# A change to a kernel

A Trainium2 kernel in raw Bass. Each change is traced through the code before it is run; then its result is given, and at the end why.

## The kernel

This version passes the check below. Parts that the changes do not touch are left out, as marked.

~~~python
from contextlib import ExitStack
import concourse.bass as bass
from concourse import mybir
F32 = mybir.dt.float32
F32R = mybir.dt.float32r
U32 = mybir.dt.uint32
ALU = mybir.AluOpType
ACT = mybir.ActivationFunctionType
AX_X = mybir.AxisListType.X
P = 128
BANK = 512
LN_EPS = 1e-5
# ... lines 13 to 16 left out
        self.B, self.N, self.D = x.shape
        self.M, self.C = ctx.shape[1], ctx.shape[2]
        self.TT = self.N // P
        self.T = self.B * self.TT
        self.DC = self.D // P
        self.CC = self.C // P
        self.H = 16
# ... lines 24 to 32 left out
class Norm:
# ... lines 34 to 36 left out
    def statistics(self, dve, rows, eps):
# ... lines 38 to 52 left out
        for _ in range(self.STEPS):
            nc.vector.tensor_tensor(tmp, guess, guess, ALU.mult)
            dve.drain()
            nc.vector.tensor_tensor(tmp, tmp, half, ALU.mult)
            dve.drain()
            nc.vector.scalar_tensor_tensor(out=guess, in0=tmp, scalar=1.5, in1=guess, op0=ALU.add, op1=ALU.mult)
            dve.drain()
        self.rstd = guess
    def apply(self, out, row, t):
        return self.nc.vector.tensor_scalar(out, row, self.mv[:, t, 0:1], self.work[:, 1, t:t + 1],
                                            ALU.subtract, ALU.mult)
def layer0(nc, s, g, bank, wide, dram):
    T, H, DH, N, D = s.TT, s.H, s.DH0, s.N, s.D
    ST = 64
    M_ROW = 2 * DH
    LAST = slice(M_ROW + 1, M_ROW + 1 + DH)
    SLOTS = 3
    PAIRS, QUADS = H // 2, H // 4
    KT = s.KT0
    SCALE = float(DH) ** -0.5
    PT_RING = 6
    with ExitStack() as ctx:
        def sb(name, shape, dt=F32):
            return ctx.enter_context(nc.sbuf_tensor("l0_" + name, shape, dt))
        def sem(name):
            return ctx.enter_context(nc.semaphore(name))
        w_qkv = sb("w_qkv", [P, s.DC, 3 * D])
        w_proj = sb("w_proj", [P, s.DC, D])
        b_proj = sb("b_proj", [P, D])
        w_in = sb("w_in", [P, s.DC, P])
        w_out = sb("w_out", [P, D])
        b_out = sb("b_out", [P, D])
        b_in = sb("b_in", [P, 1])
        w1 = sb("w1", [P, 8])
        b1 = sb("b1", [P, 8])
        w2 = sb("w2", [P, 8])
        b2 = sb("b2", [P, 1])
# ... lines 90 to 95 stand in the diff
        qT = sb("qT", [P, SLOTS, 4, N], F32R)
        max_cols = sb("max_cols", [P, T, P])
        v_ones = sb("v_ones", [P, KT, H, 2 * DH])
        probs = sb("probs", [P, PT_RING, 2, N])
        pv = sb("pv", [P, N])
        o_tok = sb("o_tok", [P, T, H, DH])
        recip = sb("recip", [P, T, 4])
        oT = sb("oT", [P, s.DC, N])
        tile_max = sb("tile_max", [P, T, H, 2])
        units = sb("units", [P, 2, N])
        gated = sb("gated", [P, N])
        s_in = sb("s_in", [P, N])
        x_bias = sb("x_bias", [P, T, D])
        stats = sb("stats", [P, T, 6])
# ... lines 110 to 115 stand in the diff
            @block.sync
            def _(sp):
                sp.dma_start(w_qkv[:], dram["w_qkvT"].rearrange("(c p) n -> p c n", p=P)).then_inc(loaded, 16)
                sp.dma_start(w_proj[:], dram["w_projT"].rearrange("(c p) n -> p c n", p=P)).then_inc(loaded, 16)
                sp.dma_start(b_proj[:], dram["b_proj"].partition_broadcast(P)).then_inc(loaded, 16)
                for half in range(2):
                    sp.dma_start(w_in[:, :, half * s.FM:(half + 1) * s.FM],
                                 dram["w_in"].rearrange("(c p) n -> p c n", p=P)).then_inc(loaded, 16)
                    rows = slice(half * s.FM, (half + 1) * s.FM)
                    sp.dma_start(w_out[rows, :], dram["w_out"]).then_inc(loaded, 16)
                    sp.dma_start(b_in[rows, :], dram["b_in"].unsqueeze(1)).then_inc(loaded, 16)
                    for dst, src in ((w1, "w1"), (b1, "b1"), (w2, "w2")):
                        sp.dma_start(dst[rows, :], dram[src][:, 8 * half:8 * half + 8]).then_inc(loaded, 16)
                sp.dma_start(b2[0:s.FM, :], dram["b2"].unsqueeze(1)).then_inc(loaded, 16)
                sp.dma_start(b_out[:], dram["b_out"].partition_broadcast(P)).then_inc(loaded, 16)
                sp.wait_ge(loaded, 16 * 17)
            @block.gpsimd
            def _(pool):
                nc.gpsimd.memset(q_stack[:], 0.0)
                nc.gpsimd.memset(k_stack[:], 0.0)
                nc.gpsimd.memset(v_ones[:], 1.0)
                nc.gpsimd.memset(qT[:].bitcast(F32), 0.0)
                nc.gpsimd.memset(max_cols[:], 0.0)
                pool.drain()
# ... lines 140 to 150 stand in the diff
        xT_act = sem("l0_xT_act")
        xT_dve = sem("l0_xT_dve")
        qk_psum = sem("l0_qk_psum")
        v_psum = sem("l0_v_psum")
        qk_split = sem("l0_qk_split")
        v_copied = sem("l0_v_copied")
        split = sem("l0_split")
# ... lines 158 to 164 stand in the diff
        negmaxT = sem("l0_negmaxT")
        rows_act = sem("l0_rows_act")
        rows_dve = sem("l0_rows_dve")
        q_psum = sem("l0_q_psum")
        q_ready = sem("l0_q_ready")
        s_psum = sem("l0_s_psum")
        exp_done = sem("l0_exp_done")
        pv_done = sem("l0_pv_done")
# ... lines 173 to 175 left out
        bias_added = sem("l0_bias_added")
        oT_psum = sem("l0_oT_psum")
        oT_act = sem("l0_oT_act")
        oT_dve = sem("l0_oT_dve")
        proj_psum = sem("l0_proj_psum")
        resid = sem("l0_resid")
        xn2_ready = sem("l0_xn2_ready")
        xT2_psum = sem("l0_xT2_psum")
        xT2_act = sem("l0_xT2_act")
        xT2_dve = sem("l0_xT2_dve")
        sin_psum = sem("l0_sin_psum")
        sin_ready = sem("l0_sin_ready")
        unit_ready = sem("l0_unit_ready")
        unit_used = sem("l0_unit_used")
        ffn_psum = sem("l0_ffn_psum")
# ... lines 191 to 318 stand in the diff
            def max_bank(n):
                return FIRST_BANKS[n % len(FIRST_BANKS)] if n < 8 * T else 4 + n % 2
            STACK_AT = (3, 5)
            with nc.Block() as block:
                @block.tensor
                def _(pe):
                    def stack_queries(quad, c):
                        p = 2 * quad + c
                        if p >= 1:
                            pe.wait_ge(q_ready, b * PAIRS + p)
                        for t in range(T):
                            src = q_stack[:, t].rearrange("p h r -> p (h r)")
                            last = nc.tensor.transpose(bank(7)[:, t * P:(t + 1) * P],
                                                       src[:, p * P:(p + 1) * P], g["ident"][:])
                        last.then_inc(q_psum, 1)
                    def transpose_max(quad):
# ... lines 335 to 338 left out
                        for t in range(T):
                            last = nc.tensor.transpose(bank(7)[:, t * P:(t + 1) * P], max_cols[:, t, :], g["ident"][:])
                        last.then_inc(negmaxT, 1)
                    def max_scores(n):
# ... lines 343 to 347 left out
                        nc.tensor.matmul(bank(max_bank(n)), qT[:, (h // 4) % SLOTS, h % 4, t * P:(t + 1) * P],
                                         kT[:, h // 2, half * BANK:(half + 1) * BANK],
# ... lines 350 to 376 left out
                            last = nc.tensor.transpose(bank(7)[:, t * P:(t + 1) * P], pv[:, t * P:(t + 1) * P], g["ident"][:])
# ... lines 378 to 412 left out
                def _(act):
# ... lines 414 to 426 left out
                    def copy_values(quad):
# ... lines 428 to 430 left out
                        nc.scalar.activation(pv[:], bank(6), ACT.Copy).then_inc(pv_copied, 1)
# ... lines 432 to 434 left out
                    for quad in range(QUADS):
                        for u in range(2 * KT):
# ... lines 437 to 440 left out
                            nc.scalar.activation(probs[:, n % PT_RING], wide(2 * (n % 2)), ACT.Exp,
                                                 scale=SCALE).then_inc(exp_done, 1)
# ... lines 443 to 448 left out
                def _(dve):
                    def normalize(quad):
# ... lines 451 to 454 left out
                        for t in range(T):
                            last = nc.vector.tensor_tensor(o_tok[:, t, 4 * quad:4 * quad + 4, :], o[:, t, :, 0:DH],
                                                           recip[:, t, :].unsqueeze(2).to_broadcast([P, 4, DH]), ALU.mult)
                        last.then_inc(o_ready, 1)
                    for quad in range(QUADS):
# ... lines 460 to 465 left out
                                normalize(quad - 2)
                        dve.drain()
                        nc.vector.tensor_reduce(out=max_cols[:, :, 0:P:32].bitcast(F32R),
                                                in_=tile_max[:, :, 4 * quad:4 * quad + 4, :], axis=AX_X, op=ALU.max,
                                                negate=True).then_inc(negmax, 1)
                        dve.wait_ge(negmaxT, b * QUADS + quad + 1)
                        for i in range(2):
                            row = i * ST + M_ROW
# ... lines 474 to 562 stand in the diff
    KT = s.KT1
    SCALE = float(DH) ** -0.5
    RING = 8
    UNITS = 2 * (KT + 1)
    ident, x_resid, gates = g["ident"], g["x"], g["gates"]
    with ExitStack() as ctx:
        def sb(name, shape, dt=F32):
            return ctx.enter_context(nc.sbuf_tensor("l1_" + name, shape, dt))
        def sem(name):
            return ctx.enter_context(nc.semaphore(name))
# ... lines 573 to 579 left out
        w_null = sb("w_null", [P, s.DC, H])
        w_null_tmp = sb("w_null_tmp", [P, H, DH])
# ... lines 582 to 584 left out
        xn = sb("xn", [P, T, D])
        xT = sb("xT", [P, s.DC, N])
        v_sb = sb("v_sb", [P, KT, s.I1])
        s_null = sb("s_null", [P, T, H])
        q1 = sb("q1", [P, 2, 2, N], F32R)
        q2 = sb("q2", [P, 2, 2, N], F32R)
# ... lines 591 to 594 left out
        probs = sb("probs", [P, RING, N])
        null_p = sb("null_p", [1, 2, N])
        p_sum = sb("p_sum", [P, 2, N])
        ones = sb("ones", [P, DH])
        denom = sb("denom", [P, N])
        oT = sb("oT", [P, PAIRS, N])
# ... lines 601 to 603 left out
        x_bias = sb("x_bias", [P, T, D])
# ... lines 605 to 608 left out
        norm = Norm(nc, T, stats, mv, work)
# ... lines 610 to 618 left out
        ctx_ready = sem("l1_ctx_ready")
        xn_ready = sem("l1_xn_ready")
        xT_psum = sem("l1_xT_psum")
        xT_act = sem("l1_xT_act")
        xT_dve = sem("l1_xT_dve")
        v_psum = sem("l1_v_psum")
# ... lines 625 to 627 left out
        qk_psum = sem("l1_qk_psum")
# ... lines 629 to 645 left out
        def tokens(b):
            return x_resid[:, b * T:(b + 1) * T, :]
        with nc.Block() as block:
            @block.sync
            def _(sp):
                sp.dma_start(ctxT[:], dram["ctxT"][0].rearrange("(c p) n -> p c n", p=P)).then_inc(ctx_ready, 16)
                sp.dma_start(wv[:], dram["wkv"][:, s.I1:2 * s.I1].rearrange("(c p) n -> p c n", p=P)).then_inc(wv_loaded, 16)
                sp.dma_start(wq[:], dram["wq"].rearrange("(c p) n -> p c n", p=P)).then_inc(wqk_loaded, 16)
                sp.dma_start(wk[:], dram["wkv"][:, 0:s.I1].rearrange("(c p) n -> p c n", p=P)).then_inc(wqk_loaded, 16)
                sp.dma_start(null_k[:], dram["null_kv"][0].partition_broadcast(P)).then_inc(small_loaded, 16)
                sp.dma_start(null_col[0:DH, :], dram["null_kv"][0].unsqueeze(1)).then_inc(small_loaded, 16)
                sp.dma_start(null_col[DH:2 * DH, :], dram["null_kv"][0].unsqueeze(1)).then_inc(small_loaded, 16)
                sp.dma_start(null_v[:], dram["null_kv"][1:2, :]).then_inc(small_loaded, 16)
                sp.dma_start(ln_scale[:], dram["ln_scale"].partition_broadcast(P)).then_inc(small_loaded, 16)
                sp.dma_start(ln_bias[:], dram["ln_bias"].partition_broadcast(P)).then_inc(small_loaded, 16)
                sp.dma_start(wo[:], dram["wo"].rearrange("(c p) n -> p c n", p=P)).then_inc(wo_loaded, 16)
                for b in range(1, s.B):
                    sp.wait_ge(qk_psum, b * PAIRS)
                    sp.dma_start(ctxT[:], dram["ctxT"][b].rearrange("(c p) n -> p c n", p=P)).then_inc(ctx_ready, 16)
            @block.tensor
            def _(pe):
                def project(g, i):
# ... lines 668 to 673 left out
                    else:
# ... lines 675 to 677 left out
                        if c == s.CC - 1:
                            last.then_inc(qk_psum, 1)
# ... lines 680 to 753 left out
                def values(b, n):
                    kt, half = divmod(n, 2)
                    if n == 0:
                        pe.wait_ge(ctx_ready, 16 * (b + 1))
# ... lines 758 to 768 left out
                    last.then_inc(v_psum, 1)
                def transpose_tokens(b):
                    pe.wait_ge(xn_ready, (b + 1) * T)
                    if b >= 1:
                        pe.wait_ge(lo_done, b * PAIRS)
                    for c in range(s.DC):
# ... lines 775 to 777 left out
                        last.then_inc(xT_psum, 1)
# ... lines 779 to 793 left out
                for b in range(s.B + 1):
# ... lines 795 to 800 left out
                    if b < s.B:
                        pe.wait_ge(xT_act, b + 1)
                        pe.wait_ge(xT_dve, b + 1)
# ... lines 804 to 836 left out
            def _(act):
                def high_parts(g):
                    q, k, i = bank(6), bank(7), g % 2
                    copies = 0
                    for j in range(2):
                        rows = slice(j * DH, (j + 1) * DH)
                        for dst, src in ((q1[0:DH, i, j, :], q), (q1[DH:P, i, j, :], q),
                                         (k1[rows, i, j, :], k), (k2[0:DH, i, j, :], k)):
                            if copies == 0:
                                act.wait_ge(qk_psum, g + 1)
# ... lines 847 to 856 left out
                def keep_values(b, n):
                    act.wait_ge(v_psum, 2 * KT * b + n + 1)
                    if b >= 1:
                        act.wait_ge(pv_done, b * PAIRS * (KT + 1))
                    nc.scalar.activation(v_sb[:, n // 2, BANK:2 * BANK], bank(1), ACT.Copy).then_inc(v_act, 1)
# ... lines 862 to 893 left out
            def _(pool):
# ... lines 895 to 916 left out
                def end_batch(b):
                    x_b = tokens(b)
# ... lines 919 to 930 left out
            def _(dve):
# ... lines 932 to 957 left out
                def norm_tokens(b):
                    x_b = tokens(b)
                    dve.drain()
                    norm.statistics(dve, lambda t: x_b[:, t, :], LN_EPS)
                    for t in range(T):
                        norm.apply(xn[:, t, :], x_b[:, t, :], t).then_inc(xn_ready, 1)
                def keep_values(b, n):
                    dve.wait_ge(v_psum, 2 * KT * b + n + 1)
                    if b >= 1:
                        dve.wait_ge(pv_done, b * PAIRS * (KT + 1))
                    nc.vector.tensor_copy(v_sb[:, n // 2, 0:BANK], bank(0)).then_inc(v_dve, 1)
# ... lines 969 to 974 left out
                def add_output(b):
                    x_b = tokens(b)
# ... lines 977 to 1035 left out
def experts(nc, s, g, bank, dram, out):
    T, D, E, N, B = s.T, s.D, s.E, s.N, s.B
    TB = s.TT
    NB = T // TB
    TOP = 2
    ROWS = 256
# ... lines 1042 to 1045 left out
    PIECE = 2
    W_SLOTS = 8
# ... lines 1048 to 1052 left out
    with ExitStack() as ctx:
        def sb(name, shape, dt=F32):
            return ctx.enter_context(nc.sbuf_tensor("moe_" + name, shape, dt))
        def sem(name):
            return ctx.enter_context(nc.semaphore(name))
        w_router = sb("w_router", [P, s.DC, E])
        b_router = sb("b_router", [P, E])
        xn = sb("xn", [P, T, D])
# ... lines 1061 to 1064 left out
        before = sb("before", [P, E, E])
# ... lines 1066 to 1084 left out
        w2 = sb("w2", [P, W_SLOTS, PIECE, D])
# ... lines 1086 to 1088 left out
        norm = Norm(nc, TB, stats, mv, work)
# ... lines 1090 to 1092 left out
        xn_ready = sem("moe_xn_ready")
        xT_psum = sem("moe_xT_psum")
        xT_act = sem("moe_xT_act")
        xT_dve = sem("moe_xT_dve")
# ... lines 1097 to 1112 left out
                def _(sp):
                    sp.dma_start(w_router[:], dram["w_router"].rearrange("(c p) n -> p c n", p=P)).then_inc(loaded, 16)
                    sp.dma_start(b_router[:], dram["b_router"].partition_broadcast(P)).then_inc(loaded, 16)
                    sp.wait_ge(zeroed, 1)
                    sp.dma_start(xs_dram.rearrange("(n p) d -> p n d", p=P),
                                 zeros[:].unsqueeze(1).to_broadcast([P, TILES * HALVES, D])).then_inc(cleared, 16)
# ... lines 1119 to 1150 left out
                def _(act):
                    for b in range(NB):
                        act.wait_ge(xT_psum, 2 * b + 1)
                        nc.scalar.activation(xT[:, 0, b * N:(b + 1) * N], bank(2 * (b % 2)), ACT.Copy).then_inc(xT_act, 1)
# ... lines 1155 to 1253 left out
                def _(act):
                    act.wait_ge(tops, 1)
                    nc.scalar.activation(top[:, 3, :], top[:, 2, :], ACT.Exp).then_inc(exped, 1)
                    act.wait_ge(weights_ready, 1)
                    for t in range(T):
                        nc.scalar.activation(first_rows[:, t, :], xn[:, t, :], ACT.Copy,
                                             scale=weight[:, 0, t:t + 1]).then_inc(first_scaled, 1)
                @block.tensor
                def _(pe):
                    pe.wait_ge(either_ready, 1)
                    flat = either[:].rearrange("p t e -> p (t e)")
                    nc.tensor.matmul(bank(0)[:, 0:T * E], lower[:], flat, start=True, stop=True).then_inc(prefix_psum, 1)
                    nc.tensor.matmul(bank(1)[:, 0:T * E], ones[:], flat, start=True, stop=True).then_inc(prefix_psum, 1)
# ... lines 1267 to 1273 left out
        gate = sb("gate", [P, 3, ROWS])
# ... lines 1275 to 1330 left out
                def transposes(i):
                    pe.wait_ge(xs_ready[i % 2], 16 * (i // 2 + 1))
                    if i >= 1:
                        pe.wait_ge(xsT_ready, i)
                    for c in range(s.DC):
                        for h in range(HALVES):
                            last = nc.tensor.transpose(bank(7)[:, c * ROWS + h * P:c * ROWS + (h + 1) * P],
                                                       xs[:, i % 2, h, c * P:(c + 1) * P], g["ident"][:])
                    last.then_inc(xsT_psum, 1)
# ... lines 1340 to 1481 left out
            def _(pool):
                for t in range(T):
                    for k in range(TOP):
                        nc.gpsimd.indirect_dma_start(
                            out=rows[k][:, t, :], out_offset=None, in_=y_dram,
                            in_offset=bass.IndirectOffsetOnAxis(ap=slot_ids[:, k, t:t + 1], axis=0)).then_inc(gathered[t], 16)
            @block.vector
            def _(dve):
                for t in range(T):
                    dve.wait_ge(gathered[t], 16 * TOP)
                    nc.vector.tensor_tensor(first_rows[:, t, :], first_rows[:, t, :], xn[:, t, :], ALU.add)
                    dve.drain()
                    nc.vector.scalar_tensor_tensor(out=g["x"][:, t, :], in0=first_rows[:, t, :], scalar=g["gates"][:, 3:4],
                                                   in1=g["x"][:, t, :], op0=ALU.mult, op1=ALU.add).then_inc(fin, 1)
            @block.sync
            def _(sp):
                for b in range(B):
                    sp.wait_ge(fin, (b + 1) * TB)
                    sp.dma_start(out[b].rearrange("(t p) n -> p t n", p=P), g["x"][:, b * TB:(b + 1) * TB, :]).then_inc(stored, 16)
                sp.wait_ge(stored, 16 * B)
def flamingo(nc, dram, out):
    s = Shapes(dram["x"], dram["ctx"], dram["w_in"], dram["w_router"], dram["moe_w1"], dram["null_kv"], dram["wq"])
    with ExitStack() as ctx:
        def sb(name, shape, dt=F32):
            return ctx.enter_context(nc.sbuf_tensor(name, shape, dt))
        psum = ctx.enter_context(nc.psum_tensor("psum", [P, 8 * BANK], F32))
        def bank(i):
            return psum[:, i * BANK:(i + 1) * BANK]
        def wide(i):
            return psum[:, i * BANK:(i + 2) * BANK]
# ... lines 1512 to 1517 left out
            def _(sp):
                for i in range(2):
                    for j, name in enumerate(("g_xattn", "g_ffn")):
                        sp.dma_start(gates_raw[:, 2 * i + j:2 * i + j + 1],
                                     dram[name][i:i + 1].partition_broadcast(P)).then_inc(gates_loaded, 16)
                for b in range(s.B):
                    sp.dma_start(g["x"][:, b * s.TT:(b + 1) * s.TT, :],
                                 dram["x"][b].rearrange("(t p) n -> p t n", p=P)).then_inc(x_loaded, 16)
                sp.wait_ge(x_loaded, 16 * s.B)
            @block.gpsimd
            def _(pool):
                nc.gpsimd.memset(g["ident"][:], 0.0)
                pool.drain()
                nc.gpsimd.affine_select(out=g["ident"][:], in_=g["ident"][:], compare_op=ALU.not_equal, fill=1.0,
                                        base=0, pattern=[[-1, P]], channel_multiplier=1)
            @block.scalar
            def _(act):
                act.wait_ge(gates_loaded, 64)
                nc.scalar.activation(g["gates"][:], gates_raw[:], ACT.Tanh)
# ... lines 1537 to 1557 left out
    dram = {k[3:]: nc.dram_tensor(k, v.shape, mybir.dt.from_np(v.dtype), kind="ExternalInput").ap()
            for k, v in arrays.items()}
    out = nc.dram_tensor("out_x", a["x"].shape, F32, kind="ExternalOutput").ap()
    flamingo(nc, dram, out)
    result = run_bass_kernel_spmd(nc, [arrays], core_ids=[0])
    return result.results[0]["out_x"]
~~~

## The check

Each version is built for the chip and then run in the instruction-level simulator with its race detector on. The run must end, and the outputs must be finite and agree with the reference within bounds. A version can fail by a data race, a semaphore race, a deadlock, NaN or inf, wrong values, a read of memory that it has not written, or a refusal by the build. The simulator fills memory that was never written with NaN and refuses most reads of bytes that still belong to an earlier tile. The race detector takes semaphore waits and drains, with what follows from them, as order. Queue order serves between TensorE's matmuls and transposes, except in the row-tile case below; on another engine it does not order a compute instruction's write after an earlier compute instruction's read, whatever the distance. It also counts as data races, when nothing orders them, two engines on one PSUM bank and 32-partition quadrant, reads included; two matmuls from different row tiles of one tiling mode into one bank and quadrant; and two Pool instructions in which different Q7 cores both read or both write the same 16 partitions, the cores being counted from each operand's start partition. A wait on an engine's compute instruction covers its earlier compute instructions. Most reads of SBUF or PSUM bytes last written under another tensor's name are refused, padding included.

## Change 1, to the kernel above

~~~diff
--- before.py
+++ after.py
@@ -90,6 +90,8 @@
         ctx_sb = sb("ctx_sb", [P, T, 2 * D])
         xn = sb("xn", [P, T, D])
         xT = sb("xT", [P, s.DC, N])
+        ffn_xn = sb("ffn_xn", [P, T, D])
+        ffn_xT = sb("ffn_xT", [P, s.DC, N])
         q_stack = sb("q_stack", [P, T, H, ST])
         k_stack = sb("k_stack", [P, 2, H, ST])
         kT = sb("kT", [P, PAIRS, KT * P], F32R)
@@ -110,6 +112,7 @@
         mv = sb("mv", [P, T, 2])
         work = sb("work", [P, 4, T])
         norm = Norm(nc, T, stats, mv, work)
+        norm_ffn = Norm(nc, T, sb("ffn_stats", [P, T, 6]), sb("ffn_mv", [P, T, 2]), sb("ffn_work", [P, 4, T]))
         loaded = sem("l0_weights_loaded")
         filled = sem("l0_constants_filled")
         with nc.Block() as block:
@@ -140,11 +143,6 @@
                 nc.gpsimd.memset(b2[s.FM:P, :], 0.0)
                 pool.drain()
                 nc.gpsimd.memset(k_stack[:, :, :, M_ROW:M_ROW + 1], 1.0)
-        with nc.Block() as block:
-            @block.vector
-            def _(dve):
-                nc.vector.tensor_scalar(b_proj[:], b_proj[:], g["gates"][:, 0:1], None, ALU.mult)
-                nc.vector.tensor_scalar(b_out[:], b_out[:], g["gates"][:, 1:2], None, ALU.mult)
         ctx_ready = sem("l0_ctx_ready")
         xn_ready = sem("l0_xn_ready")
         xT_psum = sem("l0_xT_psum")
@@ -158,7 +156,6 @@
         dup = sem("l0_dup")
         tr_psum = sem("l0_tr_psum")
         tr_act = sem("l0_tr_act")
-        tr_dve = sem("l0_tr_dve")
         max_psum = sem("l0_max_psum")
         max_read = sem("l0_max_read")
         negmax = sem("l0_negmax")
@@ -191,128 +188,252 @@
         ffn_done = sem("l0_ffn_done")
         NI = s.KT0
         NCTX = s.KT0 - T
+        EARLY = 2
+        def tokens(b):
+            return g["x"][:, b * T:(b + 1) * T, :]
         def item_banks(i):
-            return (6, 7) if i % 2 == 0 else (0, 1)
-        def key_source(kt):
-            return k_stack[:, kt % 2]
-        for b in range(s.B):
-            x_b = g["x"][:, b * T:(b + 1) * T, :]
+            return 4 if i < NCTX and i % 2 == 0 else 6
+        def projected(t):
+            return (bank(4), bank(5)) if t % 2 == 0 else (bank(2), bank(3))
+        def split_parts(src, dst, low):
+            src = src.rearrange("p (h d) -> p h d", h=H)
+            nc.vector.tensor_copy(dst[:, :, 0:DH].bitcast(F32R), src)
+            nc.vector.drain()
+            return nc.vector.tensor_tensor(dst[:, :, low], src, dst[:, :, 0:DH], ALU.subtract)
+        def split_keys(src, kt):
+            return split_parts(src, k_stack[:, kt % 2], slice(DH, 2 * DH))
+        def split_context(dve, b, t):
+            if t >= 2:
+                dve.wait_ge(tr_psum, b * NI + t - 1)
+            split_keys(ctx_sb[:, t, 0:D], t).then_inc(split, 1)
+        def norm_tokens(dve, b):
+            dve.drain()
+            norm.statistics(dve, lambda t: tokens(b)[:, t, :], LN_EPS)
+            for t in range(T):
+                norm.apply(xn[:, t, :], tokens(b)[:, t, :], t).then_inc(xn_ready, 1)
+        def copy_high(pool, b, kt):
+            pool.wait_ge(split, b * (NCTX + T) + kt + 1)
+            k = k_stack[:, kt % 2]
+            nc.gpsimd.tensor_copy(k[:, :, LAST], k[:, :, 0:DH]).then_inc(dup, 1)
+        with nc.Block() as block:
+            @block.sync
+            def _(sp):
+                sp.dma_start(ctx_sb[:], dram["ctx"][0].rearrange("(t p) n -> p t n", p=P)).then_inc(ctx_ready, 16)
+            @block.vector
+            def _(dve):
+                norm_tokens(dve, 0)
+                nc.vector.tensor_scalar(b_proj[:], b_proj[:], g["gates"][:, 0:1], None, ALU.mult)
+                nc.vector.tensor_scalar(b_out[:], b_out[:], g["gates"][:, 1:2], None, ALU.mult)
+                dve.wait_ge(ctx_ready, 16)
+                for t in range(EARLY):
+                    split_context(dve, 0, t)
+            @block.gpsimd
+            def _(pool):
+                for t in range(EARLY):
+                    copy_high(pool, 0, t)
+        for b in range(s.B + 1):
+            before, now = b >= 1, b < s.B
             with nc.Block() as block:
-                @block.sync
-                def _(sp):
-                    sp.dma_start(ctx_sb[:], dram["ctx"][b].rearrange("(t p) n -> p t n", p=P)).then_inc(ctx_ready, 16)
+                @block.tensor
+                def _(pe):
+                    def transpose_keys(i):
+                        if i >= 2:
+                            pe.wait_ge(tr_act, b * NI + (i - 1 if i < NCTX else i))
+                        pe.wait_ge(dup, b * (NCTX + T) + i + 1)
+                        src = k_stack[:, i % 2].rearrange("p h r -> p (h r)")
+                        for p in range(PAIRS):
+                            dst = bank(item_banks(i) + p // 4)[:, (p % 4) * P:(p % 4 + 1) * P]
+                            last = nc.tensor.transpose(dst, src[:, p * P:(p + 1) * P], g["ident"][:])
+                        last.then_inc(tr_psum, 1)
+                    def project(t):
+                        if t >= 2:
+                            pe.wait_ge(split, b * (NCTX + T) + NCTX + t - 1)
+                            pe.wait_ge(v_copied, b * T + t - 1)
+                        elif t == 1 and before:
+                            pe.wait_ge(sin_ready, b)
+                        qk, v = projected(t)
+                        for c in range(s.DC):
+                            last = nc.tensor.matmul(qk[:, 0:2 * D], xT[:, c, t * P:(t + 1) * P], w_qkv[:, c, 0:2 * D],
+                                                    start=(c == 0), stop=(c == s.DC - 1))
+                        last.then_inc(qk_psum, 1)
+                        for c in range(s.DC):
+                            last = nc.tensor.matmul(v[:, 0:D], xT[:, c, t * P:(t + 1) * P], w_qkv[:, c, 2 * D:3 * D],
+                                                    start=(c == 0), stop=(c == s.DC - 1))
+                        last.then_inc(v_psum, 1)
+                    def result(t):
+                        return bank(t // 2)[:, t % 2 * D:(t % 2 + 1) * D]
+                    if before:
+                        for c in range(s.DC):
+                            for t in range(T):
+                                src = o_tok[:, t].rearrange("p h d -> p (h d)")
+                                last = nc.tensor.transpose(bank(2 + c)[:, t * P:(t + 1) * P], src[:, c * P:(c + 1) * P],
+                                                           g["ident"][:])
+                            last.then_inc(oT_psum, 1)
+                    if now:
+                        transpose_keys(0)
+                        transpose_keys(1)
+                    if before:
+                        pe.wait_ge(oT_act, b)
+                        pe.wait_ge(oT_dve, b)
+                        for t in range(T):
+                            for c in range(s.DC):
+                                last = nc.tensor.matmul(result(t), oT[:, c, t * P:(t + 1) * P], w_proj[:, c, :],
+                                                        start=(c == 0), stop=(c == s.DC - 1))
+                            last.then_inc(proj_psum, 1)
+                    if now:
+                        transpose_keys(2)
+                    if before:
+                        pe.wait_ge(xn2_ready, b * T)
+                        for c in range(s.DC):
+                            for t in range(T):
+                                last = nc.tensor.transpose(bank(2 + c)[:, t * P:(t + 1) * P],
+                                                           ffn_xn[:, t, c * P:(c + 1) * P], g["ident"][:])
+                            last.then_inc(xT2_psum, 1)
+                        pe.wait_ge(xT2_act, b)
+                        pe.wait_ge(xT2_dve, b)
+                        for c in range(s.DC):
+                            last = nc.tensor.matmul(bank(2), w_in[:, c, :], ffn_xT[:, c, :], start=(c == 0),
+                                                    stop=(c == s.DC - 1))
+                        last.then_inc(sin_psum, 1)
+                    if now:
+                        transpose_keys(3)
+                        pe.wait_ge(xn_ready, (b + 1) * T)
+                        pe.wait_ge(tr_act, b * NI + NCTX - 1)
+                        for c in range(s.DC):
+                            for t in range(T):
+                                last = nc.tensor.transpose(bank(4 + c)[:, t * P:(t + 1) * P],
+                                                           xn[:, t, c * P:(c + 1) * P], g["ident"][:])
+                            last.then_inc(xT_psum, 1)
+                        pe.wait_ge(xT_act, b + 1)
+                        pe.wait_ge(xT_dve, b + 1)
+                        project(0)
+                        project(1)
+                    if before:
+                        pe.wait_ge(unit_used, b * 8)
+                        for t in range(T):
+                            nc.tensor.matmul(result(t), gated[:, t * P:(t + 1) * P], w_out[:],
+                                             start=True, stop=True).then_inc(ffn_psum, 1)
+                    if now:
+                        for t in range(T):
+                            transpose_keys(NCTX + t)
+                            if t + 2 < T:
+                                project(t + 2)
+                @block.scalar
+                def _(act):
+                    def keep_keys(i):
+                        act.wait_ge(tr_psum, b * NI + i + 1)
+                        nc.scalar.activation(kT[:, :, i * P:(i + 1) * P],
+                                             wide(item_banks(i)).rearrange("p (a n) -> p a n", a=PAIRS),
+                                             ACT.Copy).then_inc(tr_act, 1)
+                    if before:
+                        act.wait_ge(oT_psum, 2 * b - 1)
+                        nc.scalar.activation(oT[:, 0, :], bank(2), ACT.Copy).then_inc(oT_act, 1)
+                    if now:
+                        for i in range(NCTX - 1):
+                            keep_keys(i)
+                    if before:
+                        act.wait_ge(xT2_psum, 2 * b - 1)
+                        nc.scalar.activation(ffn_xT[:, 0, :], bank(2), ACT.Copy).then_inc(xT2_act, 1)
+                    if now:
+                        keep_keys(NCTX - 1)
+                        act.wait_ge(xT_psum, 2 * b + 1)
+                        nc.scalar.activation(xT[:, 0, :], bank(4), ACT.Copy).then_inc(xT_act, 1)
+                    if before:
+                        act.wait_ge(sin_ready, b)
+                        for i in range(8):
+                            if i >= 2:
+                                act.wait_ge(unit_used, 8 * (b - 1) + i - 1)
+                            nc.scalar.activation(units[:, i % 2, :], s_in[:], ACT.Relu, bias=b1[:, i:i + 1],
+                                                 scale=w1[:, i:i + 1]).then_inc(unit_ready, 1)
+                    if now:
+                        for t in range(T):
+                            act.wait_ge(v_psum, b * T + t + 1)
+                            nc.scalar.activation(v_ones[:, NCTX + t, :, 0:DH],
+                                                 projected(t)[1][:, 0:D].rearrange("p (h d) -> p h d", h=H),
+                                                 ACT.Copy).then_inc(v_copied, 1)
+                            keep_keys(NCTX + t)
+                @block.gpsimd
+                def _(pool):
+                    def keep_values(t):
+                        nc.gpsimd.tensor_copy(v_ones[:, t, :, 0:DH], ctx_sb[:, t, D:2 * D].rearrange("p (h d) -> p h d", h=H))
+                    def add_bias(bias):
+                        for t in range(T):
+                            nc.gpsimd.tensor_tensor(x_bias[:, t, :], tokens(b - 1)[:, t, :], bias[:],
+                                                    ALU.add).then_inc(bias_added, 1)
+                    if before:
+                        add_bias(b_proj)
+                    if now:
+                        copy_high(pool, b, 2)
+                        for t in range(NCTX):
+                            keep_values(t)
+                    if before:
+                        pool.wait_ge(resid, b * T)
+                        add_bias(b_out)
+                    if now:
+                        copy_high(pool, b, 3)
+                        for t in range(T):
+                            kt = NCTX + t
+                            copy_high(pool, b, kt)
+                            nc.gpsimd.tensor_copy(q_stack[:, t, :, DH:2 * DH], q_stack[:, t, :, 0:DH])
                 @block.vector
                 def _(dve):
-                    n_split = b * (NCTX + 2 * T)
-                    def evacuate(i):
-                        dve.wait_ge(tr_psum, b * NI + i + 1)
-                        nc.vector.tensor_copy(kT[:, 4:8, i * P:(i + 1) * P],
-                                              bank(item_banks(i)[1]).rearrange("p (a n) -> p a n", a=4)
-                                              ).then_inc(tr_dve, 1)
-                    def split_keys(src, dst):
-                        src = src.rearrange("p (h d) -> p h d", h=H)
-                        nc.vector.tensor_copy(dst[:, :, 0:DH].bitcast(F32R), src)
+                    def result(t):
+                        return bank(t // 2)[:, t % 2 * D:(t % 2 + 1) * D]
+                    def add_result(ready, t, gate):
+                        dve.wait_ge(ready, (b - 1) * T + (t // 2 + 1) * 2)
+                        x_t = tokens(b - 1)[:, t, :]
+                        return nc.vector.scalar_tensor_tensor(out=x_t, in0=result(t), scalar=gate, in1=x_bias[:, t, :],
+                                                              op0=ALU.mult, op1=ALU.add)
+                    def split_projected(t):
+                        dve.wait_ge(qk_psum, b * T + t + 1)
+                        dve.wait_ge(tr_psum, b * NI + NCTX + t - 1)
+                        qk = projected(t)[0]
+                        split_parts(qk[:, 0:D], q_stack[:, t], LAST)
+                        split_keys(qk[:, D:2 * D], NCTX + t).then_inc(split, 1)
+                    if before:
+                        dve.wait_ge(oT_psum, 2 * b)
+                        nc.vector.tensor_copy(oT[:, 1, :], bank(3)).then_inc(oT_dve, 1)
+                    if now:
+                        split_context(dve, b, 2)
+                    if before:
+                        for t in range(T):
+                            dve.wait_ge(bias_added, 2 * (b - 1) * T + t + 1)
+                            add_result(proj_psum, t, g["gates"][:, 0:1]).then_inc(resid, 1)
                         dve.drain()
-                        return nc.vector.tensor_tensor(dst[:, :, DH:2 * DH], src, dst[:, :, 0:DH], ALU.subtract)
-                    def split_queries(src, dst):
-                        src = src.rearrange("p (h d) -> p h d", h=H)
-                        nc.vector.tensor_copy(dst[:, :, 0:DH].bitcast(F32R), src)
-                        dve.drain()
-                        return nc.vector.tensor_tensor(dst[:, :, LAST], src, dst[:, :, 0:DH], ALU.subtract)
-                    norm.statistics(dve, lambda t: x_b[:, t, :], LN_EPS)
-                    for t in range(T):
-                        norm.apply(xn[:, t, :], x_b[:, t, :], t).then_inc(xn_ready, 1)
-                    dve.wait_ge(ctx_ready, 16 * (b + 1))
-                    for t in range(NCTX):
-                        if t >= 2:
-                            dve.wait_ge(tr_psum, b * NI + t - 1)
-                        split_keys(ctx_sb[:, t, 0:D], key_source(t)).then_inc(split, 1)
-                        if t >= 1:
-                            evacuate(t - 1)
-                    evacuate(NCTX - 1)
-                    dve.wait_ge(xT_psum, 2 * b + 2)
-                    nc.vector.tensor_copy(xT[:, 1, :], bank(3)).then_inc(xT_dve, 1)
-                    for t in range(T):
-                        dve.wait_ge(qk_psum, b * T + t + 1)
-                        kt = NCTX + t
-                        dve.wait_ge(tr_psum, b * NI + kt - 1)
-                        qk = bank(2 + 2 * (t % 2))
-                        split_queries(qk[:, 0:D], q_stack[:, t])
-                        split_keys(qk[:, D:2 * D], key_source(kt)).then_inc(split, 1)
-                        if t >= 1:
-                            evacuate(kt - 1)
-                    evacuate(NI - 1)
-                @block.gpsimd
-                def _(pool):
-                    pool.wait_ge(ctx_ready, 16 * (b + 1))
-                    for t in range(NCTX):
-                        pool.wait_ge(split, b * (NCTX + T) + t + 1)
-                        nc.gpsimd.tensor_copy(key_source(t)[:, :, LAST], key_source(t)[:, :, 0:DH]).then_inc(dup, 1)
-                        nc.gpsimd.tensor_copy(v_ones[:, t, :, 0:DH],
-                                              ctx_sb[:, t, D:2 * D].rearrange("p (h d) -> p h d", h=H))
-                    for t in range(T):
-                        pool.wait_ge(split, b * (NCTX + T) + NCTX + t + 1)
-                        nc.gpsimd.tensor_copy(q_stack[:, t, :, DH:2 * DH], q_stack[:, t, :, 0:DH])
-                        ks = key_source(NCTX + t)
-                        pool.drain()
-                        nc.gpsimd.tensor_copy(ks[:, :, LAST], ks[:, :, 0:DH]).then_inc(dup, 1)
-                @block.scalar
-                def _(act):
-                    def evacuate(i):
-                        act.wait_ge(tr_psum, b * NI + i + 1)
-                        nc.scalar.activation(kT[:, 0:4, i * P:(i + 1) * P],
-                                             bank(item_banks(i)[0]).rearrange("p (a n) -> p a n", a=4),
-                                             ACT.Copy).then_inc(tr_act, 1)
-                    for t in range(NCTX):
-                        evacuate(t)
-                    act.wait_ge(xT_psum, 2 * b + 1)
-                    nc.scalar.activation(xT[:, 0, :], bank(2), ACT.Copy).then_inc(xT_act, 1)
-                    for t in range(T):
-                        act.wait_ge(v_psum, b * T + t + 1)
-                        nc.scalar.activation(v_ones[:, NCTX + t, :, 0:DH],
-                                             bank(3 + 2 * (t % 2))[:, 0:D].rearrange("p (h d) -> p h d", h=H),
-                                             ACT.Copy).then_inc(v_copied, 1)
-                        if t >= 1:
-                            evacuate(NCTX + t - 1)
-                    evacuate(NI - 1)
-                @block.tensor
-                def _(pe):
-                    def transposes(i):
-                        if i >= 2:
-                            pe.wait_ge(tr_act, b * NI + i - 1)
-                            pe.wait_ge(tr_dve, b * NI + i - 1)
-                        src = key_source(i).rearrange("p h r -> p (h r)")
-                        for p in range(PAIRS):
-                            dst = bank(item_banks(i)[p // 4])[:, (p % 4) * P:(p % 4 + 1) * P]
-                            last = nc.tensor.transpose(dst, src[:, p * P:(p + 1) * P], g["ident"][:])
-                        last.then_inc(tr_psum, 1)
-                    for t in range(NCTX):
-                        pe.wait_ge(dup, b * (NCTX + T) + t + 1)
-                        transposes(t)
-                    pe.wait_ge(xn_ready, (b + 1) * T)
-                    for c in range(s.DC):
+                        norm_ffn.statistics(dve, lambda t: tokens(b - 1)[:, t, :], LN_EPS)
                         for t in range(T):
-                            last = nc.tensor.transpose(bank(2 + c)[:, t * P:(t + 1) * P],
-                                                       xn[:, t, c * P:(c + 1) * P], g["ident"][:])
-                        last.then_inc(xT_psum, 1)
-                    pe.wait_ge(xT_act, b + 1)
-                    pe.wait_ge(xT_dve, b + 1)
-                    for t in range(T + 1):
-                        if t < T:
-                            if t >= 2:
-                                pe.wait_ge(split, b * (NCTX + T) + NCTX + t - 1)
-                                pe.wait_ge(v_copied, b * T + t - 1)
-                            for c in range(s.DC):
-                                last = nc.tensor.matmul(bank(2 + 2 * (t % 2))[:, 0:2 * D], xT[:, c, t * P:(t + 1) * P],
-                                                        w_qkv[:, c, 0:2 * D], start=(c == 0), stop=(c == s.DC - 1))
-                            last.then_inc(qk_psum, 1)
-                            for c in range(s.DC):
-                                last = nc.tensor.matmul(bank(3 + 2 * (t % 2))[:, 0:D], xT[:, c, t * P:(t + 1) * P],
-                                                        w_qkv[:, c, 2 * D:3 * D], start=(c == 0), stop=(c == s.DC - 1))
-                            last.then_inc(v_psum, 1)
-                        if t >= 1:
-                            pe.wait_ge(dup, b * (NCTX + T) + NCTX + t)
-                            transposes(NCTX + t - 1)
+                            norm_ffn.apply(ffn_xn[:, t, :], tokens(b - 1)[:, t, :], t).then_inc(xn2_ready, 1)
+                        dve.wait_ge(xT2_psum, 2 * b)
+                        nc.vector.tensor_copy(ffn_xT[:, 1, :], bank(3)).then_inc(xT2_dve, 1)
+                    if now:
+                        split_context(dve, b, 3)
+                    if before:
+                        dve.wait_ge(sin_psum, b)
+                        nc.vector.tensor_scalar(s_in[:], bank(2), b_in[:, 0:1], None, ALU.add).then_inc(sin_ready, 1)
+                    if now:
+                        dve.wait_ge(xT_psum, 2 * b + 2)
+                        nc.vector.tensor_copy(xT[:, 1, :], bank(5)).then_inc(xT_dve, 1)
+                    if before:
+                        for i in range(8):
+                            dve.wait_ge(unit_ready, 8 * (b - 1) + i + 1)
+                            if i == 0:
+                                nc.vector.tensor_scalar(gated[:], units[:, 0, :], w2[:, 0:1], b2[:, 0:1], ALU.mult,
+                                                        ALU.add).then_inc(unit_used, 1)
+                            else:
+                                dve.drain()
+                                nc.vector.scalar_tensor_tensor(out=gated[:], in0=units[:, i % 2, :], scalar=w2[:, i:i + 1],
+                                                               in1=gated[:], op0=ALU.mult, op1=ALU.add).then_inc(unit_used, 1)
+                    if now:
+                        split_projected(0)
+                    if before:
+                        dve.wait_ge(bias_added, 2 * b * T)
+                        for t in range(T):
+                            add_result(ffn_psum, t, g["gates"][:, 1:2]).then_inc(ffn_done, 1)
+                    if now:
+                        for t in range(1, T):
+                            split_projected(t)
+            if not now:
+                break
             UNITS = QUADS * KT * 2
             MAXES = H * T * 2
             FIRST_BANKS = (4, 5, 0, 1, 2, 3)
@@ -474,89 +595,22 @@
                             last = nc.vector.tensor_copy(qT[row:row + 1, quad % SLOTS, 2 + i, :],
                                                          bank(7)[64 + 32 * i:64 + 32 * i + 1, :])
                         last.then_inc(rows_dve, 1)
+                    if b + 1 < s.B:
+                        norm_tokens(dve, b + 1)
                     normalize(QUADS - 2)
+                    if b + 1 < s.B:
+                        dve.wait_ge(ctx_ready, 16 * (b + 2))
+                        for t in range(EARLY):
+                            split_context(dve, b + 1, t)
                     normalize(QUADS - 1)
-            with nc.Block() as block:
-                @block.gpsimd
-                def _(pool):
-                    for t in range(T):
-                        nc.gpsimd.tensor_tensor(x_bias[:, t, :], x_b[:, t, :], b_proj[:], ALU.add).then_inc(bias_added, 1)
-                    for t in range(T):
-                        pool.wait_ge(resid, b * T + t + 1)
-                        nc.gpsimd.tensor_tensor(x_bias[:, t, :], x_b[:, t, :], b_out[:], ALU.add).then_inc(bias_added, 1)
-                @block.tensor
-                def _(pe):
-                    for c in range(s.DC):
-                        for t in range(T):
-                            src = o_tok[:, t].rearrange("p h d -> p (h d)")
-                            last = nc.tensor.transpose(bank(4 + c)[:, t * P:(t + 1) * P], src[:, c * P:(c + 1) * P],
-                                                       g["ident"][:])
-                        last.then_inc(oT_psum, 1)
-                    pe.wait_ge(oT_act, b + 1)
-                    pe.wait_ge(oT_dve, b + 1)
-                    for t in range(T):
-                        for c in range(s.DC):
-                            last = nc.tensor.matmul(bank(t)[:, 0:D], oT[:, c, t * P:(t + 1) * P], w_proj[:, c, :],
-                                                    start=(c == 0), stop=(c == s.DC - 1))
-                        last.then_inc(proj_psum, 1)
-                    pe.wait_ge(xn2_ready, (b + 1) * T)
-                    for c in range(s.DC):
-                        for t in range(T):
-                            last = nc.tensor.transpose(bank(4 + c)[:, t * P:(t + 1) * P],
-                                                       xn[:, t, c * P:(c + 1) * P], g["ident"][:])
-                        last.then_inc(xT2_psum, 1)
-                    pe.wait_ge(xT2_act, b + 1)
-                    pe.wait_ge(xT2_dve, b + 1)
-                    for c in range(s.DC):
-                        last = nc.tensor.matmul(bank(6), w_in[:, c, :], xT[:, c, :], start=(c == 0), stop=(c == s.DC - 1))
-                    last.then_inc(sin_psum, 1)
-                    pe.wait_ge(unit_used, (b + 1) * 8)
-                    for t in range(T):
-                        nc.tensor.matmul(bank(t)[:, 0:D], gated[:, t * P:(t + 1) * P], w_out[:],
-                                         start=True, stop=True).then_inc(ffn_psum, 1)
-                @block.scalar
-                def _(act):
-                    act.wait_ge(oT_psum, 2 * b + 1)
-                    nc.scalar.activation(oT[:, 0, :], bank(4), ACT.Copy).then_inc(oT_act, 1)
-                    act.wait_ge(xT2_psum, 2 * b + 1)
-                    nc.scalar.activation(xT[:, 0, :], bank(4), ACT.Copy).then_inc(xT2_act, 1)
-                    act.wait_ge(sin_ready, b + 1)
-                    for i in range(8):
-                        if i >= 2:
-                            act.wait_ge(unit_used, 8 * b + i - 1)
-                        nc.scalar.activation(units[:, i % 2, :], s_in[:], ACT.Relu, bias=b1[:, i:i + 1],
-                                             scale=w1[:, i:i + 1]).then_inc(unit_ready, 1)
-                @block.vector
-                def _(dve):
-                    dve.wait_ge(oT_psum, 2 * b + 2)
-                    nc.vector.tensor_copy(oT[:, 1, :], bank(5)).then_inc(oT_dve, 1)
-                    for t in range(T):
-                        dve.wait_ge(proj_psum, b * T + t + 1)
-                        dve.wait_ge(bias_added, 2 * b * T + t + 1)
-                        nc.vector.scalar_tensor_tensor(out=x_b[:, t, :], in0=bank(t)[:, 0:D], scalar=g["gates"][:, 0:1],
-                                                       in1=x_bias[:, t, :], op0=ALU.mult, op1=ALU.add).then_inc(resid, 1)
-                    dve.drain()
-                    norm.statistics(dve, lambda t: x_b[:, t, :], LN_EPS)
-                    for t in range(T):
-                        norm.apply(xn[:, t, :], x_b[:, t, :], t).then_inc(xn2_ready, 1)
-                    dve.wait_ge(xT2_psum, 2 * b + 2)
-                    nc.vector.tensor_copy(xT[:, 1, :], bank(5)).then_inc(xT2_dve, 1)
-                    dve.wait_ge(sin_psum, b + 1)
-                    nc.vector.tensor_scalar(s_in[:], bank(6), b_in[:, 0:1], None, ALU.add).then_inc(sin_ready, 1)
-                    for i in range(8):
-                        dve.wait_ge(unit_ready, 8 * b + i + 1)
-                        if i == 0:
-                            nc.vector.tensor_scalar(gated[:], units[:, 0, :], w2[:, 0:1], b2[:, 0:1], ALU.mult,
-                                                    ALU.add).then_inc(unit_used, 1)
-                        else:
-                            dve.drain()
-                            nc.vector.scalar_tensor_tensor(out=gated[:], in0=units[:, i % 2, :], scalar=w2[:, i:i + 1],
-                                                           in1=gated[:], op0=ALU.mult, op1=ALU.add).then_inc(unit_used, 1)
-                    dve.wait_ge(bias_added, 2 * (b + 1) * T)
-                    for t in range(T):
-                        dve.wait_ge(ffn_psum, b * T + t + 1)
-                        nc.vector.scalar_tensor_tensor(out=x_b[:, t, :], in0=bank(t)[:, 0:D], scalar=g["gates"][:, 1:2],
-                                                       in1=x_bias[:, t, :], op0=ALU.mult, op1=ALU.add).then_inc(ffn_done, 1)
+                if b + 1 < s.B:
+                    @block.sync
+                    def _(sp):
+                        sp.dma_start(ctx_sb[:], dram["ctx"][b + 1].rearrange("(t p) n -> p t n", p=P)).then_inc(ctx_ready, 16)
+                    @block.gpsimd
+                    def _(pool):
+                        for t in range(EARLY):
+                            copy_high(pool, b + 1, t)
 def layer1(nc, s, g, bank, dram):
     T, H, DH, N, D = s.TT, s.H, s.DH1, s.N, s.D
     PAIRS = H // 2
~~~

### Trace

1. Hunks in order.
- New SBUF: `ffn_xn` [P,T,D] and `ffn_xT` [P,DC,N].
- A second `Norm`, with its own stats, mv and work.
- The block that scales `b_proj` and `b_out` goes, and so does semaphore `tr_dve`.
- The large hunk adds helpers and an opening block. It also adds a loop over `s.B + 1` whose first block merges the tail of batch b-1 with the projections of batch b, under new PSUM banks.
- The last hunk puts `norm_tokens(dve, b + 1)`, two early key splits, the next `ctx_sb` DMA and two `copy_high` calls into the attention block, and removes the old tail block.

2. Shapes. `c * ROWS + h * P` in one bank with ROWS 256 gives DC=2, D=256. T*P columns fill one bank, so T=4, N=512. H=16, DH=16, PAIRS=8, KT=8, so NI=8 and NCTX=4.

3. Space. Growth is 4096+4096+192 = 8384 bytes per partition. The printed layer0 tensors were about 177,000 bytes (kT 32768, qT and probs 24576 each, q_stack and v_ones 16384 each, and so on), giving about 185,400. x adds 4096 per batch. Against about 208 KiB there is room for four batches with over 10 KB left. B is not printed, so the sum cannot be finished; nothing shows an overflow.

4. Opening block. DVE writes `xn` from tokens(0), scales the biases, waits `ctx_ready` 16, and splits items 0 and 1 into k_stack slots 0 and 1. The weights were awaited by `sp.wait_ge(loaded, 16 * 17)` in an earlier block, and the k_stack fill is a block earlier too. Pool waits split 1 and 2 and writes LAST. Does the first loop block read `ctx_sb` on Pool without a ctx wait? `keep_values` follows `copy_high(pool, b, 2)`, whose split increment comes after DVE's `ctx_ready` wait. That orders it.

5. Key items and banks. `item_banks`: 0→4,5; 1→6,7; 2→4,5; 3→6,7; 4..7→6,7. PE waits on tr_act, relative to 8b: item 2 waits 1 (item 0 copied), item 3 waits 2, item 4 waits 4, item 7 waits 7. Each bank pair's last reader is covered. `keep_keys` reads all 1024 columns with ACT through `wide`, matching kT[:, 0:8, 128 columns], so no DVE half remains to await and the dropped `tr_dve` leaves no printed wait.

6. k_stack reuse. Item 2 waits tr_psum 8b+1 and item 3 waits 8b+2. `split_projected(0)` waits 8b+3 (item 2 transposed), and t=3 waits 8b+6 for slot 1 (item 5). Pool's LAST write follows split, hence the PE read. Early items of b+1 run in the attention block, after the block in which items 6 and 7 were transposed; the printed attention lines read q_stack and kT only.

7. Projection banks. xT transposes write banks 4,5 after tr_act 8b+3, so item 2 has left them. project(0) takes 4,5 after xT_act and xT_dve. project(1) takes 2,3: was bank 2 still being read into `s_in`? `pe.wait_ge(sin_ready, b)` stands before it, and bank 3's reader was awaited as `xT2_dve`. project(2) waits split 8b+5 and v_copied 4b+1; project(3) waits 8b+6 and 4b+2. Both are the previous tenants of their pair. DVE takes the first bank of a pair and ACT the second, so those readers do not share a bank.

8. Tail banks. oT uses 2,3, then xT2 uses 2,3 after oT_act and oT_dve, then sin uses 2 after both xT2 copies. `result(t)` packs two 256-column halves in banks 0,1. Does the second half's start spoil the first? The Trainium skill says that the first matmul of a group clears has_written bits over the bank, not data; the t=0 group has already ended, so its sum stands. Would DVE read bank 0 while PE writes its other half? `(t // 2 + 1) * 2` makes it wait for both halves. The FFN overwrite waits unit_used 8b, which DVE increments after its projection reads.

9. Can b=1 deadlock?
- PE does oT, keys 0 and 1 (dup 9, 10 from the earlier block), then projection after the oT copies.
- DVE copies oT, splits item 2 once tr_psum is 9, then adds the projection; Pool has added b_proj, and makes dup 11.
- PE does key 2, then awaits xn2 from DVE, transposes, and computes sin. ACT has kept items 0..2 before xT2.
- DVE copies xT2, splits item 3 and makes s_in. Pool, after resid 4, adds b_out and makes dup 12.
- PE does key 3, xT, project 0 and 1. ACT keeps item 3, copies xT, then runs units against DVE.
- unit_used 8 frees the FFN matmuls. DVE's `split_projected(0)` before them needs only qk_psum 5 and tr_psum 11.
- Items 4..7 then advance through split, dup, tr_act and v_copied.

No engine waits on a later step of a waiter. For b=0 the `before` parts vanish evenly; at b=B only the tail runs and then breaks.

10. Counts. bias_added for b=1: 1..4, then 8 = 2bT. resid waits 4. oT_psum and xT2_psum wait 2b-1 and 2b. sin_ready waits b, unit_ready 8(b-1)+i+1, ffn_psum 4(b-1)+2 and +4. ctx_ready for b+1 is 16(b+2), and each DMA is awaited before the next is issued. Every one of these but `ctx_ready` is raised by the compute instructions of a single engine, and each `ctx_ready` DMA is awaited before the next is issued, so no different increments can meet a wait.

11. Same-engine hazards. `norm_tokens` opens with `dve.drain()`, so stats, mv and work are not overwritten under the last apply. norm_ffn has its own arrays and a drain after the residual. The FFN `add_result` overwrites x that norm_ffn read; the drains in the gated chain stand between. x_bias is rewritten by Pool only after resid bT, and the FFN result waits for all of Pool's reads of x. `split_parts` drains between its copy and subtract. On Pool, the removed drain stood between a q_stack copy and a k_stack copy: disjoint tensors, all from partition 0, so no core overlap.

12. Attention block additions. The ctx DMA overwrites `ctx_sb`, whose items were read in the preceding block. `xn` for b+1 is read by PE only in the next block. Between the last two `normalize` calls now lie waits that SP satisfies independently. `o_tok` is read after the block.

13. Unseen lines. Attention lines 335 to 465 are partly left out; whether any names `x_b`, `key_source` or `tr_dve` cannot be shown, but no printed line does.

14. Weighing. No failure is followed to its end. The riskiest new access is project(1) overwriting bank 2 in the merged block, closed by `pe.wait_ge(sin_ready, b)`. Residual risk lies in space with a large B and in omitted lines. The forecast is a pass.

Verdict before the run: it passes the check (chance of passing: 86 in 100).

### Result

The version passed the check.

## Why change 1 passed

A near version failed with a data race:

~~~text
PsumBankConflict: PSUM bank conflict (core 0): PE WRITE(psum) and the earlier Activation READ(psum) both use PSUM bank 4, partitions 0-31, and nothing orders them: the earlier instruction is Activation instruction #4 and engine PE is only synchronized with Activation instructions through #3.
Prior Instruction I-325 : ACT Activation wait:S[l0_tr_psum]>=3 out=[dt.float32r@l0_kT_set+256:[[8192, 128], [1024, 8], [1, 128]]] in=[dt.float32@psum_set+2048:[[4096, 128], [1, 1024]], 0, 1, 0] func=ActivationFunctionType.Copy  update:S[l0_tr_act]++1
[cut]
~~~

From that version to this one:

~~~diff
--- before.py
+++ after.py
@@ -299,4 +299,5 @@
                         transpose_keys(3)
                         pe.wait_ge(xn_ready, (b + 1) * T)
+                        pe.wait_ge(tr_act, b * NI + NCTX - 1)
                         for c in range(s.DC):
                             for t in range(T):
~~~

The easiest place to break is the reuse of banks 4 and 5 in the merged block. `item_banks` now puts context items 0 and 2 there, and the token transposes then write `bank(4 + c)`. Formerly keys used `(6, 7)` or `(0, 1)` and tokens used `bank(2 + c)`, so the two never met.

`transpose_keys(3)` waits only for `tr_act` 8b+2, which covers items 0 and 1. `pe.wait_ge(tr_act, b * NI + NCTX - 1)` asks for 8b+3: item 2's copy is done before PE writes.

The near version differs by that line alone. Its earlier instruction is I-325, with `wait:S[l0_tr_psum]>=3`, input `psum_set+2048` (bank 4) and output `l0_kT_set+256`: the copy of item 2 at b=0. The PE write is not named; it is likely the first `xn` transpose into `bank(4)`. Only b=0 is exposed. From b=1, PE has already waited `xT2_act`, which ACT raises after keeping items 0 to 2.

The deciding rule is in the check's text and the message: two engines on one PSUM bank and quadrant need an order. The Trainium skill also says that the hardware does not arbitrate such a collision but raises an error. Neither version's behaviour on a chip was run.

The trace in hindsight. The forecast was right. Step 7 decided it: "xT transposes write banks 4,5 after tr_act 8b+3, so item 2 has left them" is exactly the order that the near version lacked. Step 14 instead named project(1) into bank 2 as the riskiest access; its wait `sin_ready` does close that, but no run shown tests it.

Step 6 is false in "the printed attention lines read q_stack and kT only": they also read `qT`, `max_cols`, `tile_max`, `pv` and others; apart from the added early key splits and `copy_high` calls, none of the printed ones reads `k_stack`, which is what the step needed. The other waits, counts and byte sums recount correctly.

Steps 3 and 13 rested on an unprinted B and left-out lines; the pass settles both for this build.

To carry over. When a change moves two uses of PSUM into the same banks, check that the writer is ordered after the last reader, by a wait on that reader's own count or on anything that covers it, and do so on the first loop trip, where waits under a condition such as `before` are absent.
